# Deformable convolution, causal attention and expert-routed feed-forward on eight images

A Trainium2 kernel in raw Bass, and a series of changes to it. Each change is traced through the code, then its result is given.

The kernel takes eight 32 × 32 images of 64 channels through group normalisation, offset sampling with convolution, attention, and a feed-forward layer whose 32 experts choose tokens. TensorE transposes and multiplies into the eight PSUM banks, ScalarE and VectorE copy the banks out and do the elementwise work, GpSimd normalises and clears, and DMAs move images and intermediate tables. The images are pipelined through per-engine turn functions, and a flag computed from the largest offset selects a slower general path. The functions ending in `_tail` then pool the chosen tokens, run both expert layers and add the results to the tokens. Order between engines comes from hand-placed semaphores, most of them incremented by the producing instruction, and awaited with `wait_ge`.

## The inputs

The reference program's inputs, by name, type and shape:

~~~text
x: float32 [8, 32, 32, 64]
L0_conv_kernel: float32 [3, 3, 64, 64]
L0_conv_bias: float32 [64]
L0_conv_offset_w: float32 [3, 3, 64, 18]
L0_conv_offset_b: float32 [18]
L1_attn_Wq: float32 [64, 64]
L1_attn_bq: float32 [64]
L1_attn_Wk: float32 [64, 64]
L1_attn_bk: float32 [64]
L1_attn_Wv: float32 [64, 64]
L1_attn_bv: float32 [64]
L1_ffn_gate_w: float32 [32, 64]
L1_ffn_gate_b: float32 [32]
L1_ffn_weight1: float32 [32, 65, 256]
L1_ffn_weight2: float32 [32, 257, 64]
~~~

## The kernel

This version passes the check below. Parts that the changes do not touch are left out, as marked.

~~~python
from contextlib import ExitStack
import numpy as np
import concourse.bass as bass
from concourse import mybir
F32 = mybir.dt.float32
BF16 = mybir.dt.bfloat16
I32 = mybir.dt.int32
ALU = mybir.AluOpType
ACT = mybir.ActivationFunctionType
AX = mybir.AxisListType
B, H, W, C = 8, 32, 32, 64
T = H * W
P = 128
NT = T // P
BR = P // W
K = 3
NCH = NT + 1
HALO = 3
PR = 38
OCH = 2 * K * K
HB = 512
E, HID, TOP = 32, 256, 8
GI = P // E
NG = B // GI
LIMIT = 2.0
WIN = 2 * BR
GN_EPS, LN_EPS = 1e-5, 1e-5
NEG = -2.0 ** 43
LOWEST = -2.0 ** 127
ONE = 1
KINDS = 6
PW = BR * W
PIECES = T // PW
REACH = 5
WQ, WK, WV = 0, P, 2 * P
VW = C + 1
WCOLS = WV + 2 * VW
# ... lines 38 to 61 left out
def below(value):
    return max(value, 0) if isinstance(value, int) else value
def at_most(value, most):
    return min(value, most) if isinstance(value, int) else value
def build(nc, dram, out):
    table, at = constants()
    x_blk = dram["x"].rearrange("b (t r) w c -> b (r w) t c", r=BR)
    near = nc.dram_tensor("near", (B, PIECES, K * K, KINDS * PW), F32, kind="Internal").ap()
    images = nc.dram_tensor("images", (B, C, T), F32, kind="Internal").ap()
    shifts = nc.dram_tensor("shifts", (B, P, 2 * P), F32, kind="Internal").ap()
    with ExitStack() as ctx:
        def sb(name, shape, dt=F32):
            return ctx.enter_context(nc.sbuf_tensor(name, shape, dt))
        def sem(name):
            return ctx.enter_context(nc.semaphore(name))
        const = sb("const", [P, table.shape[1]])
        def cst(name):
            return const[:, at[name][0]:at[name][1]]
        tok = sb("tok", [P, B, NT, C])
# ... lines 81 to 83 left out
        psum = ctx.enter_context(nc.psum_tensor("psum", [P, 8, HB], F32))
        ln2 = sb("ln2", [P, B, NT, C])
        logit_rows = sb("logits", [P, NG, T])
        logits = [logit_rows[:, g, :] for g in range(NG)]
        pm = sb("pm", [P, NG, T])
        with ExitStack() as conv:
            def csb(name, shape, dt=F32):
                return conv.enter_context(nc.sbuf_tensor(name, shape, dt))
            def csem(name):
                return conv.enter_context(nc.semaphore(name))
# ... lines 94 to 96 left out
            kbias = csb("kbias", [P, 2])
            prep = Offsets(csb, csem, cst, psum, tok, img, flag, near, images, shifts, x_blk, s_past)
            convolve_and_attend(nc, dram, cst, const, at, psum, tok, x_blk, prep, near, images, shifts, img, flag, kern,
                                kbias, wrow, gate, ln2, logits, pm, s_past, out)
class Offsets:
    def __init__(self, sb, sem, cst, psum, tok, img, flag, near, images, shifts, x_blk, s_past):
        self.cst, self.psum, self.tok, self.img, self.flag = cst, psum, tok, img, flag
        self.near, self.images, self.shifts, self.x_blk, self.s_past = near, images, shifts, x_blk, s_past
        self.ow_pair = sb("ow_pair", [P, K, 32])
# ... lines 106 to 108 left out
        self.tents = sb("tents", [P, 2, KINDS * PW])
        self.st = sb("st", [C, 2, 6])
        self.mv = sb("mv", [C, 2])
        self.gs = sb("gs", [C, 8])
        self.mx = sb("mx", [P, B + 1])
# ... lines 114 to 118 left out
        self.s_near = sem("s_near")
        self.s = {n: sem("p_" + n) for n in ("pad0 x_t raw_lo raw_hi st mv grp gcp vv rs1 rstd nmr pn off_mm off_sb t_raw t_abs "
                                             "t_ok mx m1 m2 m3 m4").split()}
    def bank(self, b):
        return 4 if b == 1 else 0
    def rows(self, b):
        return self.img[0:C, b % 2, HALO:HALO + H, :]
    def half_rows(self, b, h):
        return self.rows(b).rearrange("c (q h r) w -> c q h (r w)", h=2, r=BR)[:, :, h, :]
    def load(self, sync, b):
        sync.dma_start(self.tok[:, b, :, :], self.x_blk[b]).then_inc(self.s_x[min(b, 2)], 16)
    def second_half(self, sync, b):
        sync.wait_ge(self.s["pn"], b + 1)
        sync.dma_start(self.img[C:P, b % 2, HALO - 1:HALO - 1 + H, :], self.rows(b)).then_inc(self.s_up[b % 2], 16)
        sync.dma_start(self.images[b].rearrange("c (h w) -> c h w", w=W), self.rows(b)).then_inc(self.s_img[b % 2], 16)
    def keep_tents(self, sync, b):
        to = self.near[b]
        sync.wait_ge(self.s["off_sb"], b + 1)
        sync.dma_start(self.shifts[b].rearrange("p (h q) -> p h q", h=2), self.offT[:, :, :]).then_inc(self.s_shift[b % 2], 16)
        sync.wait_ge(self.s["t_ok"], b + 1)
        for j in range(4):
            place = to[2 * j:2 * j + 2].rearrange("h a n -> a h n")
            sync.dma_start(place[:, :, PW:], self.tents[32 * j:32 * j + K * K, :, PW:]).then_inc(self.s_near, 16)
            sync.dma_start(place[:, :, 0:PW], self.tents[32 * j + K * K:32 * j + OCH, :, 0:PW]).then_inc(self.s_near, 16)
    def tents_kept(self, eng, b):
        eng.wait_ge(self.s_near, 16 * 8 * (b + 1))
    def to_channels(self, pe, b):
        pe.wait_ge(self.s_x[min(b, 2)], 16 if b < 2 else 16 * (B - 2))
        for q in range(NT // 2):
            ins = pe.transpose(self.psum[:, self.bank(b), q * P:(q + 1) * P],
                               self.tok[:, b, 2 * q:2 * q + 2, :].rearrange("p t c -> p (t c)"), self.cst("ident"))
        ins.then_inc(self.s["x_t"], 1)
    def keep_raw(self, eng, b, h):
        eng.wait_ge(self.s["x_t"], b + 1)
        if b >= 2:
            eng.wait_ge(self.s_img[b % 2], 16 * (b // 2))
        src = self.psum[C * h:C * h + C, self.bank(b), :].rearrange("c (q n) -> c q n", n=P)
        if h == 0:
            eng.activation(self.half_rows(b, h), src, ACT.Copy).then_inc(self.s["raw_lo"], 1)
        else:
            eng.tensor_copy(self.half_rows(b, h), src).then_inc(self.s["raw_hi"], 1)
    def statistics(self, dve, b):
        dve.wait_ge(self.s["raw_lo"], b + 1)
        dve.wait_ge(self.s["raw_hi"], b + 1)
        for n in range(2):
            dve.bn_stats(self.st[:, n, :], self.rows(b)[:, 16 * n:16 * n + 16, :].rearrange("c h w -> c (h w)")
                         ).then_inc(self.s["st"], 1)
        dve.wait_ge(self.s["st"], 2 * b + 2)
        if b > 0:
            dve.wait_ge(self.s["grp"], b)
        dve.bn_aggr(self.mv[:, :], self.st[:, :, :]).then_inc(self.s["mv"], 1)
    def group_place(self, b):
        return self.psum[0:C, self.bank(b) + (1 if b == 1 else 0), 0:3]
    def group_sums(self, pe, b):
        grp = self.group_place(b)
        pe.wait_ge(self.s["mv"], b + 1)
        pe.matmul(grp[:, 0:2], self.cst("same")[0:C, 0:C], self.mv[:, :], start=True, stop=True)
        pe.matmul(grp[:, 2:3], self.cst("diff")[0:C, 0:C], self.mv[:, 0:1], start=True, stop=True).then_inc(self.s["grp"], 1)
    def scales(self, dve, b):
        gs = self.gs
        dve.wait_ge(self.s["grp"], b + 1)
        if b > 0:
            dve.wait_ge(self.s["pn"], b)
        dve.tensor_copy(gs[:, 0:3], self.group_place(b)).then_inc(self.s["gcp"], 1)
        dve.wait_ge(self.s["gcp"], b + 1)
        dve.scalar_tensor_tensor(gs[:, 3:4], gs[:, 2:3], gs[:, 2:3], gs[:, 1:2],
                                 ALU.mult, ALU.add).then_inc(self.s["vv"], 1)
    def normalise(self, pool, b):
        gs = self.gs
        pool.wait_ge(self.s["vv"], b + 1)
        pool.sem_inc(self.s_past, 1)
        pool.tensor_scalar(gs[:, 3:4], gs[:, 3:4], GN_EPS, None, ALU.add).then_inc(self.s["rs1"], 1)
        pool.wait_ge(self.s["rs1"], b + 1)
        pool.tensor_tensor(gs[:, 4:5], gs[:, 3:4], self.cst("half")[0:C, 0:1], ALU.pow).then_inc(self.s["rstd"], 1)
        pool.wait_ge(self.s["rstd"], b + 1)
        pool.tensor_scalar(self.rows(b), self.rows(b), gs[:, 0:1], gs[:, 4:5], ALU.subtract, ALU.mult).then_inc(self.s["pn"], 1)
    def offsets(self, pe, b):
        img, ow_pair, ow_last = self.img, self.ow_pair, self.ow_last
# ... lines 197 to 214 left out
    def leave(self, act, b):
        act.wait_ge(self.s["off_mm"], b + 1)
        if b > 0:
            act.wait_ge(self.s["t_raw"], b)
            act.wait_ge(self.s_shift[(b - 1) % 2], 16 * ((b - 1) // 2 + 1))
            act.wait_ge(self.s["mx"], b)
        act.activation(self.offT[:, :, :], self.psum[:, 0, 0:2 * P].rearrange("p (h q) -> p h q", h=2), ACT.Identity,
                       bias=self.ob[:, 0:1]).then_inc(self.s["off_sb"], 1)
    def distances(self, dve, b):
        kinds = self.cst("kinds").rearrange("p (k n) -> p k n", k=KINDS)
        if b > 0:
            self.tents_kept(dve, b - 1)
# ... lines 227 to 231 left out
        dve.tensor_reduce(self.mx[:, b:b + 1], self.offT[:, :, :], AX.XY, ALU.max,
                          apply_absolute_value=True).then_inc(self.s["mx"], 1)
    def tent(self, act, b, step):
        now = self.tents[:, :, PW:]
        if step == 0:
            act.wait_ge(self.s["t_raw"], b + 1)
            act.activation(now, now, ACT.Abs).then_inc(self.s["t_abs"], 1)
        else:
            act.wait_ge(self.s["t_abs"], b + 1)
            act.activation(now, now, ACT.Relu, bias=1.0, scale=-1.0).then_inc(self.s["t_ok"], 1)
    def largest_of_all(self, dve):
        dve.wait_ge(self.s["mx"], B)
        dve.tensor_reduce(self.mx[:, B:B + 1], self.mx[:, 0:B], AX.X, ALU.max).then_inc(self.s["m1"], 1)
    def largest_in_row(self, pe):
        pe.wait_ge(self.s["m1"], 1)
        pe.transpose(self.psum[0:1, 0, 0:P], self.mx[:, B:B + 1], self.cst("ident")).then_inc(self.s["m2"], 1)
    def largest_shift(self, dve):
        dve.wait_ge(self.s["m2"], 1)
        dve.tensor_reduce(self.mrow[:, 0:1], self.psum[0:1, 0, 0:P].rearrange("p (j c) -> p j c", c=32)[:, :, 0:K * K],
                          AX.XY, ALU.max).then_inc(self.s["m3"], 1)
        dve.wait_ge(self.s["m3"], 1)
        dve.tensor_scalar(self.flag[:, :], self.mrow[:, 0:1], LIMIT, None, ALU.is_ge).then_inc(self.s["m4"], 1)
def convolve_and_attend(nc, dram, cst, const, at, psum, tok, x_blk, prep, near, images, shifts, img, flag, kern, kbias, wrow,
                        gate, ln2, logits, pm, s_past, out):
    ident, mask, fold = cst("ident"), cst("mask"), cst("fold")
    DEEP = 4
    XN = NT * K * K * W
    KX = K * W
    NG4 = B * PIECES
    STG, RING, ZRING = 3, 4, 3
    RROWS = RING * BR
    DIAG = (RROWS + 1) * W
    WN = K * REACH * RROWS * W
    with ExitStack() as ctx:
        def sb(name, shape, dt=F32):
            return ctx.enter_context(nc.sbuf_tensor(name, shape, dt))
        def sem(name):
            return ctx.enter_context(nc.semaphore(name))
# ... lines 270 to 323 left out
        NP = len(pieces)
        def alone(a):
            return isinstance(a, int) and a == B - 1
        def score_bank(t, a):
            return 2 if alone(a) and t % 2 else 4
        def wide(t, a):
            n = (t // 2 + 1) * P
            return psum[:, score_bank(t, a):score_bank(t, a) + 2, 0:n]
        def column(j):
            return (j % 2) * HB + j // 2 * P
        def prob_bank(n, a):
            return 1 if alone(a) and n % 2 else 6
        chunks = [(t, j, min(4, t + 1 - j)) for t in range(NT) for j in range(0, t + 1, 4)]
        NCK = len(chunks)
        of_block = [[n for n, c in enumerate(chunks) if c[0] == t] for t in range(NT)]
        PE_TURN = dict(
# ... lines 340 to 355 left out
        PE_LAST = dict(
# ... lines 357 to 367 left out
        PE_LATE = dict(
# ... lines 369 to 376 left out
        ACT_TURN = dict(
# ... lines 378 to 394 left out
        ACT_LAST = dict(
# ... lines 396 to 405 left out
        ACT_LATE = dict(
# ... lines 407 to 412 left out
        DVE_TURN = dict(
# ... lines 414 to 429 left out
        DVE_LAST = dict(
# ... lines 431 to 441 left out
        DVE_LATE = dict(
# ... lines 443 to 448 left out
        def turn_tables(turn, last, late, b):
            if b < B:
                return turn, turn, turn["n"]
            return last, late, 0
        def stands(at, name, n):
            return at.get(name, -1) == n
        def which(at, name, n):
            return at[name].index(n) if n in at.get(name, ()) else None
        def mix_piece(pe, m, bank, done):
            ks, cs = pieces[m]
            for n, c in enumerate(range(cs.start, cs.stop)):
                width = (ks.stop - ks.start) * K * C
                rhs = kp[:, 0:2, :] if ks.start == 0 else kp[:, 2, :]
                first = BR * c + ks.start
                ins = pe.matmul(psum[:, bank, n * width:(n + 1) * width],
                                img[:, 0, first:first + BR, :].rearrange("c r w -> c (r w)"), rhs,
                                start=True, stop=True)
            ins.then_inc(done, 1)
        def keep_piece(act, m, bank, done):
            ks, cs = pieces[m]
            shape = dict(k=ks.stop - ks.start, c=cs.stop - cs.start)
            n = shape["k"] * shape["c"] * K * C
            act.activation(mix[:, ks, cs, :], psum[:, bank, 0:n].rearrange("p (k c f) -> p k c f", **shape),
                           ACT.Copy).then_inc(done, 1)
        def add_to_tokens(dve, b, done):
            x1 = tok[:, b, :, :].rearrange("p t f -> p (t f)")
            dve.tensor_tensor(x1, psum[:, 3, :], x1, ALU.add).then_inc(done, 1)
        def load_flag(eng):
            return eng.value_load(flag[0:1, 0:1], min_val=0, max_val=1)
        def alive(b):
            return not isinstance(b, int) or 0 <= b < B
        def logit_place(a):
            group, r = divmod(a % B, GI)
            return group, slice(E * r, E * r + E)
        def image(a):
            return a % B
        def load_piece(sync, q):
            b, p = divmod(q, PIECES)
            if p == 0:
                prep.tents_kept(sync, b)
            if q >= STG:
                sync.wait_ge(f["w_ok"], K * (q - STG + 1))
            for kx in range(K):
                taps = near[b, p, K * kx:K * kx + K, :].rearrange("a n -> (a n)").unsqueeze(0)
                sync.dma_start(stage[W * kx:W * kx + W, q % STG].rearrange("p k n q -> p (k n q)"),
                               taps.to_broadcast([W, K * KINDS * PW])).then_inc(s_stage[q % STG], 16)
        def pool_norm(pool, a, before):
            pool.wait_ge(s["ln2"], before)
            norm.gpsimd(pool, tok[:, image(a)], u[:, a % 2, :, 1:], a, s["ln"], s["pv"],
                        ONE + max(a - 1, 0) * (NT // 2), 1)
        def pool_norm2(pool, a, before):
            pool.wait_ge(s["ln"], before)
            norm2.gpsimd(pool, tok[:, image(a)], ln2[:, image(a)], a, s["ln2"], s["xt2"], ONE + a)
        def pool_turn(pool, b):
            if alive(b - 1) and b < B:
                pool_norm(pool, b - 1, ONE + max(b - 2, 0))
            if b == B:
                norm.root(pool, B - 1)
            if alive(b - 2) and b <= B:
                pool_norm2(pool, b - 2, ONE + min(b, B - 1))
            if alive(b) and alive(b + 2):
                prep.normalise(pool, b + 2)
        def column_tents(act, q, step):
            dx = stage[0:KX, q % STG, :, 0, :]
            if step == 0:
                act.wait_ge(s_stage[q % STG], K * 16 * (q // STG + 1))
                act.activation(dx, dx, ACT.Abs, bias=cst("negx")[0:KX, 0:1]).then_inc(f["abs"], 1)
            else:
                act.wait_ge(f["abs"], q + 1)
                act.activation(dx, dx, ACT.Relu, bias=1.0, scale=-1.0).then_inc(f["tx"], 1)
        def keep_rows(act, q):
            act.wait_ge(f["z_mm"], q + 1)
            if q >= ZRING:
                act.wait_ge(f["mm"], 2 * (q - ZRING) + 2)
            act.activation(zring[0:KX, q % ZRING].rearrange("p (s e) f -> p e s f", e=2),
                           psum[0:KX, 0:2, 0:2 * K * C].rearrange("p e (s f) -> p e s f", s=2),
                           ACT.Copy).then_inc(f["z_sb"], 1)
        def conv_leave(act, b, half):
            act.wait_ge(f["mm"], 2 * PIECES * b + (10 if half == 0 else 2 * PIECES))
            if b > 0:
                act.wait_ge(f["xo"], b)
            act.activation(conv_sb[:, half * HB:(half + 1) * HB], psum[:, 2 + half, :], ACT.Identity,
                           bias=kbias[:, 1:2]).then_inc(f["conv_ok"], 1)
        def act_leave(act, a, n):
            t, j, nb = chunks[n]
            if j == 0 and t % 2 == 0:
                act.wait_ge(s["pv"], ONE + a * (NT // 2) + max(0, (t - DEEP) // 2 + 1))
            act.wait_ge(s["pt"], ONE + a * NCK + n + 1)
            act.activation(pT[:, t % DEEP, j * P:(j + nb) * P], psum[:, prob_bank(n, a), 0:nb * P],
                           ACT.Copy).then_inc(s["pe"], 1)
        def keep_channels(act, kept, done):
            act.activation(kept[:, :], psum[:, 0, :], ACT.Copy).then_inc(done, 1)
        def act_attention(act, a, n, at):
            if stands(at, "keys", n):
                act.wait_ge(s["xt"], ONE + a + 1)
                keep_channels(act, keys, s["lnT"])
            if stands(at, "query", n):
                act.wait_ge(s["qk"], ONE + a + 1)
                act.activation(asked[:, 0, :], psum[:, 0, :], ACT.Copy).then_inc(s["q_sb"], 1)
            if which(at, "turned", n) is not None:
                act_leave(act, a, which(at, "turned", n))
# ... lines 550 to 563 left out
            if stands(at, "values", n):
                act.wait_ge(s["pv"], ONE + (a + 1) * (NT // 2))
                act.wait_ge(s["ot"], ONE + a)
                act.activation(oT[:, :], psum[:, 7, :], ACT.Copy).then_inc(s["oT"], 1)
        def act_turn(act, b):
            at, late, past = turn_tables(ACT_TURN, ACT_LAST, ACT_LATE, b)
# ... lines 570 to 594 left out
        def dve_attention(dve, a, n, at):
# ... lines 596 to 616 left out
            if t is not None:
                dve.wait_ge(s["sc"], ONE + a * NT + t + 1)
                dve.tensor_reduce(negmax[:, t:t + 1], wide(t, a), AX.XY, ALU.max, negate=True).then_inc(s["mx"], 1)
            if stands(at, "share", n):
                weighted = psum[:, 6:8, 0:NT // 2 * VW].rearrange("p k (i f) -> p k i f", f=VW)
# ... lines 622 to 643 left out
        def weights(dve, q, ky):
            rows = wring[0:KX, 0:WN].rearrange("p (k d r) -> p k d r", k=K, d=REACH)
            place = slice(q % RING * PW, (q % RING + 1) * PW)
            if ky == 0:
                dve.wait_ge(f["tx"], q + 1)
                if q >= RING:
                    dve.wait_ge(f["mm"], 2 * (q - RING + 1) + 2)
            dve.tensor_tensor(rows[:, ky, :, place], stage[0:KX, q % STG, ky, 1:, :],
                              stage[0:KX, q % STG, ky, 0, :].unsqueeze(1).to_broadcast([KX, REACH, PW]),
                              ALU.mult).then_inc(f["w_ok"], 1)
# ... lines 654 to 682 left out
        def take_shared(pe, user, i):
# ... lines 684 to 686 left out
            if last == "lift":
                pe.wait_ge(prep.s["raw_lo"], j + 1)
                pe.wait_ge(prep.s["raw_hi"], j + 1)
            if last == "groups":
                pe.wait_ge(prep.s["gcp"], j + 1)
# ... lines 692 to 705 left out
        def pe_mask(pe, a, t):
            pe.wait_ge(s["ex"], ONE + a * NT + (max(t - 1, 0) if alone(a) else t))
            if t == 1 and alone(a):
                pe.wait_ge(s["x1"], ONE + a + 1)
# ... lines 710 to 729 left out
        def pe_turn_prob(pe, a, n):
            t, j, nb = chunks[n]
            pe.wait_ge(s["ex"], ONE + a * NT + t + 1)
            if n == 0:
                pe.wait_ge(s["at"], ONE + a)
            if n == 1 and alone(a):
                pe.wait_ge(s["lg_sb"], ONE + a)
            pe.wait_ge(s["pe"], ONE + a * NCK + (max(n - 1, 0) if alone(a) else n))
            for m in range(nb):
                ins = pe.transpose(psum[:, prob_bank(n, a), m * P:(m + 1) * P],
                                   prob[:, t % 2, column(j + m):column(j + m) + P], ident)
            ins.then_inc(s["pt"], 1)
        def pe_values(pe, a, t):
            pe.wait_ge(s["pe"], ONE + a * NCK + of_block[t + 1][-1] + 1)
# ... lines 744 to 752 left out
        def to_channels(pe, tokens, done):
            for q in range(NT // 2):
                ins = pe.transpose(psum[:, 0, q * P:(q + 1) * P],
                                   tokens[:, 2 * q:2 * q + 2, :].rearrange("p t c -> p (t c)"), ident)
            ins.then_inc(done, 1)
# ... lines 758 to 836 left out
        def conv_back(pe, b):
            pe.wait_ge(f["conv_ok"], 2 * b + 2)
            for t in range(NT):
                ins = pe.matmul(psum[:, 3, t * C:(t + 1) * C], conv_sb[:, t * P:(t + 1) * P], fold, start=True, stop=True)
            ins.then_inc(f["xo"], 1)
# ... lines 842 to 870 left out
        def load_experts(sync):
            for name, dst in (("w1", w1), ("w2", w2), ("b2", b2), ("pick", pick)):
                sync.dma_start(dst, dram[name]).then_inc(s_w, 16)
        def fast_path_over(eng):
            eng.wait_ge(s["lg_sb"], ONE + B)
            eng.wait_ge(s["ln2"], ONE + B)
            eng.wait_ge(choice.s_tk, 1)
# ... lines 878 to 906 left out
        def act_again(act):
            fast_path_over(act)
            with act.Fori(0, B) as b:
# ... lines 910 to 918 left out
                with act.Fori(0, NT // 2) as jt:
                    for h in range(2):
# ... lines 921 to 925 left out
                        for k in range(K):
                            for c in range(NCH):
# ... lines 928 to 930 left out
                                act.activation(gT[:, c, :, :].rearrange("p x q -> p (x q)"),
                                               psum[:, 0, 0:K * P], ACT.Copy).then_inc(s["g_ev"], 1)
                        act.wait_ge(s["g_mm"], ONE + (bt + 1) * K)
                        act.activation(conv_sb[C * h:C * h + C, bass.ds(jt * P, P)], psum[0:C, 2, 0:P],
# ... lines 935 to 939 left out
        def dve_again(dve):
            fast_path_over(dve)
            dve.wait_ge(s_again, 16 * (B + 1))
            with dve.Fori(0, B) as b:
# ... lines 944 to 951 left out
                with dve.Fori(0, NT) as t:
# ... lines 953 to 955 left out
                    dve.tensor_tensor(gy, dy.unsqueeze(2).to_broadcast([P, K * K, BR * NCH]),
                                      cst("yall").rearrange("p (t m) -> p t m", t=NT)[:, t, :]
                                      .unsqueeze(1).to_broadcast([P, K * K, BR * NCH]),
                                      ALU.add).then_inc(s["g_yd"], 1)
# ... lines 960 to 1023 left out
        STRIPS = P // E
        NI = E // STRIPS
        w1 = wring[0:C + 1, 0:E * HID].rearrange("p (e f) -> p e f", e=E)
        w2 = flat_stage[:, 0:2 * E * C].rearrange("p (f e c) -> p f e c", f=2, e=E)
        b2 = flat_stage[:, 2 * E * C:2 * E * C + 2 * C]
        pick = flat_stage[:, 2 * E * C + 2 * C:2 * E * C + 2 * C + NG * 2 * P].rearrange("p (g i q) -> p g i q", g=NG, i=2)
        flat_pT = pT.rearrange("p d t -> p (d t)")
        takenT = flat_pT[:, 0:NG * T].rearrange("p (g t q) -> p g t q", g=NG, t=NT)
        h_sb = flat_pT[:, NG * T:NG * T + NI * HID].rearrange("p (i f) -> p i f", i=NI)
        hT = prob.rearrange("p n t -> p (n t)").rearrange("p (i f q) -> p i f q", i=NI, f=2)
        lhs = prep.tents.rearrange("p h n -> p (h n)")[0:C + 1, 0:E * E + 2 * E]
        pooled = oT[:, 0:NG * C]
        outs = keys[:, 0:2 * C].rearrange("p (i c) -> p i c", i=2)
        rows_out = keys[:, 2 * C:4 * C].rearrange("p (g c) -> p g c", g=NG)
        BLOCK = 4 * E + 2 * STRIPS
        s_w = sem("s_w")
        r = {n: sem("r_" + n) for n in "tt tT tV po pS pt pA pV h gelu t hT o out moved rows y xA xD stA stS pad".split()}
        layer1 = psum[:, 0:4, :].rearrange("p a q -> p (a q)").rearrange("p (i q) -> p i q", i=NI)
        ON_ACT, ON_DVE = (2, 3, 6, 7), (0, 1, 4, 5)
        out_tok = out.rearrange("b (t r) w c -> (r w) b t c", r=BR)
        def expert_columns(i2, part, width):
            return lhs[part, i2 * 4 * STRIPS * E:i2 * 4 * STRIPS * E + 4 * BLOCK].rearrange(
                "c (i s) -> c i s", s=BLOCK)[:, :, 0:STRIPS * E].rearrange("c i (j k) -> c i j k", k=E)[:, :, :, width]
        def pooled_columns(g, i2):
            return (expert_columns(i2, slice(0, C), slice(GI * g, GI * g + GI)),
                    psum[0:C, 6 + g, 0:P].rearrange("c (u i j) -> c i j u", u=GI, i=NI)[:, 4 * i2:4 * i2 + 4, :, :])
        def pool_tail(pool):
            prep.tents_kept(pool, B - 1)
            pool.memset(lhs, 0.0).then_inc(r["pad"], 1)
            pool.wait_ge(r["pad"], 1)
            for i2 in range(2):
                pool.memset(expert_columns(i2, slice(C, C + 1), slice(0, B)), 1.0).then_inc(r["pad"], 1)
                pool.wait_ge(r["pad"], 2 + i2)
        def dve_tail(dve):
            dve.wait_ge(s["lg_sb"], ONE + B)
            choice1.largest(dve)
            choice1.mark(dve)
            choice1.taken(dve)
            choice1.share(dve)
            choice1.keep(dve)
            dve.wait_ge(r["tt"], 4)
            dve.tensor_copy(takenT[:, 1, 4:NT, :].rearrange("p t q -> p (t q)"), psum[:, 3, :]).then_inc(r["tV"], 1)
            dve.wait_ge(r["pad"], 3)
            dve.wait_ge(r["pt"], NG)
            for i2 in range(2):
                dst, src = pooled_columns(NG - 1, i2)
                dve.tensor_copy(dst, src).then_inc(r["pV"], 1)
            for n in range(NI // 2):
                dve.wait_ge(r["t"], n + 1)
                dve.tensor_copy(hT[:, 2 * n:2 * n + 2].rearrange("p i f q -> p (i f q)"), psum[:, 4 + n, :]
                                ).then_inc(r["hT"], 1)
            dve.wait_ge(r["o"], 1)
            dve.wait_ge(s_w, 16 * 4)
            dve.tensor_tensor(outs.rearrange("p i c -> p (i c)"), psum[:, 0, 0:2 * C], b2, ALU.add).then_inc(r["out"], 1)
            dve.wait_ge(r["moved"], 1)
            dve.tensor_copy(rows_out.rearrange("p g c -> p (g c)"), psum[:, 1, 0:NG * C]).then_inc(r["rows"], 1)
            for b in ON_DVE:
                dve.wait_ge(r["y"], b // GI + 1)
                x = tok[:, b].rearrange("p t c -> p (t c)")
                dve.tensor_tensor(x, psum[:, b, :], x, ALU.add).then_inc(r["xD"], 1)
        def act_tail(act):
            choice1.exponentials(act)
            act.wait_ge(r["pad"], 3)
            for g in range(NG):
                for half in range(2 - g):
                    act.wait_ge(r["tt"], 2 * g + half + 1)
                    act.activation(takenT[:, g, 4 * half:4 * half + 4, :].rearrange("p t q -> p (t q)"),
                                   psum[:, 2 * g + half, :], ACT.Copy).then_inc(r["tT"], 1)
                act.wait_ge(r["po"], g + 1)
                act.activation(pooled[:, g * C:(g + 1) * C], psum[:, 4 + g, 0:C], ACT.Copy).then_inc(r["pS"], 1)
                for i2 in range(2 if g == 0 else 0):
                    act.wait_ge(r["pt"], 1)
                    dst, src = pooled_columns(0, i2)
                    act.activation(dst, src, ACT.Copy).then_inc(r["pA"], 1)
            for n in range(NI // 2):
                act.wait_ge(r["h"], n + 1)
                act.activation(h_sb[:, 2 * n:2 * n + 2, :], layer1[:, 2 * n:2 * n + 2, :], ACT.Gelu).then_inc(r["gelu"], 1)
            for k, b in enumerate(ON_ACT):
                act.wait_ge(r["y"], b // GI + 1)
                act.activation(tok[:, b].rearrange("p t c -> p (t c)"), psum[:, b, :], ACT.Copy).then_inc(r["xA"], 1)
                if k % 2 == 1:
                    for m in (k - 1, k):
                        act.wait_ge(r["xA"], m + 1)
                        act.dma_start(out_tok[:, ON_ACT[m]], tok[:, ON_ACT[m]]).then_inc(r["stA"], 16)
            act.wait_ge(r["stA"], 16 * len(ON_ACT))
        def sync_tail(sync):
            for k, b in enumerate(ON_DVE):
                sync.wait_ge(r["xD"], k + 1)
                sync.dma_start(out_tok[:, b], tok[:, b]).then_inc(r["stS"], 16)
            sync.wait_ge(r["stS"], 16 * len(ON_DVE))
        def hidden_turned(pe, n):
            pe.wait_ge(r["gelu"], n + 1)
            for i in (2 * n, 2 * n + 1):
                for f in range(2):
                    m = 2 * i + f
                    ins = pe.transpose(psum[:, 4 + m // 4, m % 4 * P:(m % 4 + 1) * P], h_sb[:, i, f * P:(f + 1) * P], ident)
            ins.then_inc(r["t"], 1)
        def tokens_ahead(pe, b):
            pe.matmul(psum[:, b, :], ident, tok[:, b].rearrange("p t c -> p (t c)"), start=True, stop=False,
                      skip_group_check=True)
        def pe_tail(pe):
            pe.wait_ge(s["lg_sb"], ONE + B)
            for g in range(NG):
                pe.wait_ge((choice, choice1)[g].s_tk, 1)
                for t in range(NT):
                    ins = pe.transpose(psum[:, 2 * g + t // 4, t % 4 * P:(t % 4 + 1) * P], pm[:, g, t * P:(t + 1) * P], ident)
                    if t % 4 == 3:
                        ins.then_inc(r["tt"], 1)
                pe.wait_ge(r["tT"], 2 + g)
                if g == 1:
                    pe.wait_ge(r["tV"], 1)
                for t in range(NT):
                    for k in range(GI):
                        ins = pe.matmul(psum[E * k:E * k + E, 4 + g, 0:C], takenT[:, g, t, E * k:E * k + E],
                                        ln2[:, g * GI + k, t, :], start=(t == 0), stop=(t == NT - 1))
                ins.then_inc(r["po"], 1)
                pe.wait_ge(r["pS"], g + 1)
                pe.transpose(psum[0:C, 6 + g, 0:P], pooled[:, g * C:(g + 1) * C], ident).then_inc(r["pt"], 1)
            pe.wait_ge(s_w, 16 * 4)
            pe.wait_ge(r["pA"], 2)
            pe.wait_ge(r["pV"], 2)
            for i in range(NI):
                for j in range(STRIPS):
                    e = STRIPS * i + j
                    ins = pe.matmul(layer1[E * j:E * j + E, i, :], lhs[:, E * e:E * e + E], w1[:, e, :], start=True, stop=True)
                if i % 2 == 1:
                    ins.then_inc(r["h"], 1)
                if i % 2 == 1 and i > 2:
                    hidden_turned(pe, i // 2 - 1)
            tokens_ahead(pe, 2)
            hidden_turned(pe, NI // 2 - 1)
            for i in range(NI):
                if i == NI - 2:
                    tokens_ahead(pe, 3)
                if i % 2 == 0:
                    pe.wait_ge(r["hT"], i // 2 + 1)
                for f in range(2):
                    for j in range(STRIPS):
                        ins = pe.matmul(psum[E * j:E * j + E, 0, i // 4 * C:(i // 4 + 1) * C], hT[:, i, f, E * j:E * j + E],
                                        w2[:, f, STRIPS * i + j, :], start=(i % 4 == 0 and f == 0), stop=(i % 4 == 3 and f == 1))
            ins.then_inc(r["o"], 1)
            tokens_ahead(pe, 6)
            pe.wait_ge(r["out"], 1)
            for g in range(NG):
                for i2 in range(2):
                    ins = pe.matmul(psum[:, 1, g * C:(g + 1) * C], pick[:, g, i2, :], outs[:, i2, :],
                                    start=(i2 == 0), stop=(i2 == 1))
            ins.then_inc(r["moved"], 1)
            tokens_ahead(pe, 7)
            pe.wait_ge(r["rows"], 1)
            for g in range(NG):
                for t in range(NT):
                    for k in range(GI):
                        b = g * GI + k
                        ins = pe.matmul(psum[:, b, t * C:(t + 1) * C], pm[E * k:E * k + E, g, t * P:(t + 1) * P],
                                        rows_out[E * k:E * k + E, g, :], start=(b in ON_DVE), stop=True, skip_group_check=True)
                ins.then_inc(r["y"], 1)
        def flag_set(eng):
            eng.wait_ge(prep.s["m4"], 1)
            return load_flag(eng)
        def unless_near(eng, large, again):
            with eng.If(large < 1):
                eng.nop()
            with eng.Else():
                again(eng)
        with nc.Block() as block:
            @block.sync
            def _(sync):
                for b in range(2):
                    prep.load(sync, b)
                for name, dst in zip(late_names, late):
                    sync.dma_start(dst, dram[name]).then_inc(s_late, 16)
                for b in range(2, B):
                    prep.load(sync, b)
# ... lines 1198 to 1234 left out
            def _(act):
                act.dma_start(const[:, 0:early], dram["const"][:, 0:early]).then_inc(s_const, 16)
                act.dma_start(const[:, early:], dram["const"][:, early:]).then_inc(s_rest, 16)
                for name, dst in zip(soon_names, soon):
                    act.dma_start(dst, dram[name]).then_inc(s_rest, 16)
                act.wait_ge(prep.s["pad0"], 1)
                for b in range(2):
# ... lines 1242 to 1252 left out
                act.wait_ge(s_amm, 1)
                act.activation(wA[:, :], psum[:, 4, 0:P], ACT.Copy, scale=scale).then_inc(s_asb, 1)
                for b in range(B):
                    act_turn(act, b)
# ... lines 1257 to 1286 left out
            def _(pe):
# ... lines 1288 to 1304 left out
                pe.matmul(psum[:, 4, 0:P], wrow[0:C, 0, WQ:WQ + P], wrow[0:C, 0, WK:WK + P],
                          start=True, stop=True).then_inc(s_amm, 1)
                pe.wait_ge(s_asb, 1)
                for b in range(B):
# ... lines 1309 to 1313 left out
class Norm:
    def __init__(self, sb, sem, cst, tag, tmp, s_past):
        self.tmp = tmp
        self.small = sb(tag + "_small", [P, 3, NT])
        self.half = cst("half")
        self.s_past = s_past
        (self.s_sum, self.s_mean, self.s_xc, self.s_sq, self.s_var, self.s_eps,
         self.s_rstd) = (sem(f"{tag}_{n}") for n in ("sum", "mean", "xc", "sq", "var", "eps", "rstd"))
    def sums(self, dve, src, b):
        small = self.small
        dve.tensor_reduce(small[:, 0, :], src, AX.X, ALU.add).then_inc(self.s_sum, 1)
        dve.wait_ge(self.s_sum, b + 1)
        dve.tensor_scalar(small[:, 0, :], small[:, 0, :], -1.0 / C, None, ALU.mult).then_inc(self.s_mean, 1)
    def squares(self, dve, b):
        small = self.small
        dve.wait_ge(self.s_sq, b + 1)
        dve.tensor_reduce(small[:, 1, :], self.tmp[:, 1], AX.X, ALU.add).then_inc(self.s_var, 1)
    def vector(self, dve, tmp, src, dst, b, done, free, uses, skip=0):
        xc, sq, small = tmp[:, 0], tmp[:, 1], self.small
        def spread(x, n=C):
            return x.unsqueeze(2).to_broadcast([P, NT, n])
        dve.wait_ge(self.s_mean, b + 1)
        dve.tensor_tensor(xc, src, spread(small[:, 0, :]), ALU.add).then_inc(self.s_xc, 1)
        dve.wait_ge(self.s_xc, b + 1)
        dve.tensor_tensor(sq, xc, xc, ALU.mult).then_inc(self.s_sq, 1)
# ... lines 1339 to 1343 left out
        dve.wait_ge(free, uses)
        dve.tensor_tensor(dst, xc[:, :, skip:], spread(small[:, 2, :], C - skip), ALU.mult).then_inc(done, 1)
    def root(self, pool, b):
        pool.wait_ge(self.s_eps, b + 1)
        pool.tensor_tensor(self.small[:, 2, :], self.small[:, 2, :], self.half, ALU.pow).then_inc(self.s_rstd, 1)
    def gpsimd(self, pool, src, dst, b, done, free, uses, skip=0):
        xc, sq, small = self.tmp[:, 0], self.tmp[:, 1], self.small
        def spread(x, n=C):
            return x.unsqueeze(2).to_broadcast([P, NT, n])
        pool.wait_ge(self.s_mean, b + 1)
        pool.wait_ge(done, ONE + b)
        pool.sem_inc(self.s_past, 1)
        pool.tensor_tensor(xc, src, spread(small[:, 0, :]), ALU.add).then_inc(self.s_xc, 1)
        pool.wait_ge(self.s_xc, b + 1)
        pool.tensor_tensor(sq, xc, xc, ALU.mult).then_inc(self.s_sq, 1)
# ... lines 1359 to 1364 left out
        pool.wait_ge(free, uses)
        pool.tensor_tensor(dst, xc[:, :, skip:], spread(small[:, 2, :], C - skip), ALU.mult).then_inc(done, 1)
class Choice:
    def __init__(self, sb, sem, tag, logits, pm, work):
        self.logits, self.pm = logits, pm
        self.ex, self.left = work
        self.nmx, self.tsum, self.top = (sb(tag + "_nmx", [P, 1]), sb(tag + "_tsum", [P, 2]),
                                         sb(tag + "_top", [P, TOP]))
        (self.s_top, self.s_mx, self.s_ex, self.s_rep, self.s_flag, self.s_rc,
         self.s_tk) = (sem(f"{tag}_{n}") for n in ("top", "mx", "ex", "rep", "flag", "rc", "tk"))
    def largest(self, dve, run=0):
        dve.max(self.top[:, :], self.logits).then_inc(self.s_top, 1)
        dve.wait_ge(self.s_top, run + 1)
        dve.tensor_scalar(self.nmx[:, :], self.top[:, 0:1], -1.0, None, ALU.mult).then_inc(self.s_mx, 1)
    def exponentials(self, act, run=0):
        act.wait_ge(self.s_mx, run + 1)
        act.activation(self.ex, self.logits, ACT.Exp, bias=self.nmx[:, 0:1],
                       accum_out=self.tsum[:, 0:1]).then_inc(self.s_ex, 1)
    def mark(self, dve, run=0):
        dve.match_replace(self.left, self.top[:, :], self.logits, LOWEST).then_inc(self.s_rep, 1)
    def taken(self, dve, run=0):
        dve.wait_ge(self.s_rep, run + 1)
        dve.tensor_scalar(self.left, self.left, LOWEST / 2, None, ALU.is_lt).then_inc(self.s_flag, 1)
    def share(self, dve, run=0):
        dve.wait_ge(self.s_ex, run + 1)
        dve.reciprocal(self.tsum[:, 1:2], self.tsum[:, 0:1]).then_inc(self.s_rc, 1)
    def keep(self, dve, run=0):
        dve.wait_ge(self.s_rc, run + 1)
        dve.wait_ge(self.s_flag, run + 1)
        dve.scalar_tensor_tensor(self.pm, self.ex, self.tsum[:, 1:2], self.left, ALU.mult, ALU.mult
                                 ).then_inc(self.s_tk, 1)
def lay_out(inputs):
# ... lines 1397 to 1401 left out
    kern = np.tile(f["L0_conv_kernel"].transpose(2, 1, 0, 3).reshape(C, K, K * C), (2, 1, 1))
# ... lines 1403 to 1407 left out
    kbias = np.tile(f["L0_conv_bias"], 2).reshape(P, 1)
# ... lines 1409 to 1432 left out
    return {
# ... lines 1434 to 1442 left out
        "gate": np.concatenate([np.tile(f["L1_ffn_gate_w"].T, (2, 1)),
                                np.tile(f["L1_ffn_gate_b"], P // E)[:, None]], 1),
# ... lines 1445 to 1449 left out
def kernel(**inputs):
    import concourse.bacc as bacc
    from concourse.bass_utils import run_bass_kernel_spmd
    nc = bacc.Bacc("TRN2", target_bir_lowering=False, num_devices=1)
    arrays = {f"in_{k}": np.ascontiguousarray(v) for k, v in lay_out(inputs).items()}
    dram = {k[3:]: nc.dram_tensor(k, a.shape, F32, kind="ExternalInput").ap() for k, a in arrays.items()}
    out = nc.dram_tensor("out", (B, H, W, C), F32, kind="ExternalOutput").ap()
    build(nc, dram, out)
    return run_bass_kernel_spmd(nc, [arrays], core_ids=[0]).results[0]["out"]
~~~

## The check

Each version is built for the chip and then run in the instruction-level simulator with its race detector on. The run must end, and the outputs must be finite and agree with the reference within bounds. A version can fail by a data race (a PSUM bank conflict among them), a semaphore race, a deadlock, NaN or inf, wrong values, a read of memory that it has not written, or a refusal by the build. The simulator fills memory that was never written with NaN and refuses most reads of bytes that still belong to an earlier tile.

## Change 1, to the kernel above

This one passes the check and is taken as given; a later change starts from it.

~~~diff
--- before.py
+++ after.py
@@ -1140,8 +1140,8 @@
                 pe.wait_ge(r["pS"], g + 1)
                 pe.transpose(psum[0:C, 6 + g, 0:P], pooled[:, g * C:(g + 1) * C], ident).then_inc(r["pt"], 1)
             pe.wait_ge(s_w, 16 * 4)
-            pe.wait_ge(r["pA"], 2)
-            pe.wait_ge(r["pV"], 2)
+            pe.wait_ge(r["pA"], NG)
+            pe.wait_ge(r["pV"], NG)
             for i in range(NI):
                 for j in range(STRIPS):
                     e = STRIPS * i + j
~~~

## Change 2, to the kernel above

~~~diff
--- before.py
+++ after.py
@@ -158,9 +158,14 @@
         else:
             eng.tensor_copy(self.half_rows(b, h), src).then_inc(self.s["raw_hi"], 1)
     def statistics(self, dve, b):
-        dve.wait_ge(self.s["raw_lo"], b + 1)
-        dve.wait_ge(self.s["raw_hi"], b + 1)
-        for n in range(2):
+        if b == 0:
+            dve.wait_ge(self.s["x_t"], 1)
+            for h in range(2):
+                dve.bn_stats(self.st[:, h, :], self.psum[C * h:C * h + C, 0, :]).then_inc(self.s["st"], 1)
+        else:
+            dve.wait_ge(self.s["raw_lo"], b + 1)
+            dve.wait_ge(self.s["raw_hi"], b + 1)
+        for n in range(2 if b > 0 else 0):
             dve.bn_stats(self.st[:, n, :], self.rows(b)[:, 16 * n:16 * n + 16, :].rearrange("c h w -> c (h w)")
                          ).then_inc(self.s["st"], 1)
         dve.wait_ge(self.s["st"], 2 * b + 2)
@@ -168,10 +173,14 @@
             dve.wait_ge(self.s["grp"], b)
         dve.bn_aggr(self.mv[:, :], self.st[:, :, :]).then_inc(self.s["mv"], 1)
     def group_place(self, b):
-        return self.psum[0:C, self.bank(b) + (1 if b == 1 else 0), 0:3]
+        return self.psum[0:C, self.bank(b) + (1 if b < 2 else 0), 0:3]
     def group_sums(self, pe, b):
         grp = self.group_place(b)
         pe.wait_ge(self.s["mv"], b + 1)
+        if b == 0:
+            top = self.psum[C:P, 1, 0:3]
+            pe.matmul(top[:, 0:2], self.cst("same")[0:C, 0:C], self.mv[:, :], start=True, stop=True)
+            pe.matmul(top[:, 2:3], self.cst("diff")[0:C, 0:C], self.mv[:, 0:1], start=True, stop=True)
         pe.matmul(grp[:, 0:2], self.cst("same")[0:C, 0:C], self.mv[:, :], start=True, stop=True)
         pe.matmul(grp[:, 2:3], self.cst("diff")[0:C, 0:C], self.mv[:, 0:1], start=True, stop=True).then_inc(self.s["grp"], 1)
     def scales(self, dve, b):
~~~

The change takes image 0's statistics straight from psum bank 0 after x_t, and moves its group sums to bank 1, adding a copy on partitions C:P. Two things are to be checked: whether normalise(pool, 0) still runs only after both keep_raw writes to rows(0), and whether bank 1 is free from group_sums(0) until scales(0) has read group_place(0).

`normalise(pool, 0)` rewrites `rows(0)` in place once `vv` is 1. `vv` follows `gcp`, `grp`, `mv` and `st`, and for image 0 `st` now starts from `dve.wait_ge(self.s["x_t"], 1)`. The waits on `raw_lo` and `raw_hi` that headed this chain are skipped, so the chain no longer puts ACT's write of `half_rows(0, 0)` before the Pool's rewrite. Unless a line left out restores that order it is a fault, but it lies five semaphores downstream.

Bank 1 receives both sets of group sums. `grp` is incremented by the last matmul, and `scales` waits for it before `tensor_copy` reads `group_place(0)`. This handoff holds.

Bank 0 is met first. `bank(0)` is 0, so `keep_raw` with h = 0 has ACT read `psum[0:64, 0, :]` after `x_t`. DVE's first `bn_stats` reads the same 64 partitions after the same `x_t`. Neither waits for the other. The Trainium skill's PSUM page says two engines in one bank and quadrant at once collide, reads against reads included, and that such reads can return wrong data. The two reads race in quadrants 0 and 1.

Verdict: it fails with a data race.

Result: the version failed with a data race.

~~~text
PsumBankConflict: PSUM bank conflict (core 0): Activation READ(psum) and the earlier DVE READ(psum) both use PSUM bank 0, partitions 0-31, and nothing orders them: the earlier instruction is DVE instruction #2 and engine Activation is only synchronized with DVE instructions through #0. Two engines may not access one 2048-byte PSUM bank within the same 32-partition quadrant at the same time, reads included and whether or not their bytes overlap (here partitions 0-63 on DVE and 0-63 on Activation): the bank is one single-ported RAM per partition and the hardware does not arbitrate. On trn2 the NEFF runs to completion and NRT reports TRAINIUM_NC_ERROR_TYPE_PSUM_COLLISION (NRT_EXEC_COMPLETED_WITH_ERR, code 1004), a colliding read can return corrupted data and a colliding Activation or DVE write is mostly dropped; measured for every pairing of a PE write, an Activation read or write and a DVE read or write in one block, clean across quadrants and across banks. Order the two with a semaphore wait, or put them on different banks. (neuron-cc's scheduler fences such pairs, in a pass concourse does not run; Tile serializes the accesses to each PSUM bank.)
[cut]
~~~

## Change 3, to the kernel above

~~~diff
--- before.py
+++ after.py
@@ -1150,11 +1150,10 @@
                     ins.then_inc(r["h"], 1)
                 if i % 2 == 1 and i > 2:
                     hidden_turned(pe, i // 2 - 1)
+            hidden_turned(pe, NI // 2 - 1)
             tokens_ahead(pe, 2)
-            hidden_turned(pe, NI // 2 - 1)
+            tokens_ahead(pe, 3)
             for i in range(NI):
-                if i == NI - 2:
-                    tokens_ahead(pe, 3)
                 if i % 2 == 0:
                     pe.wait_ge(r["hT"], i // 2 + 1)
                 for f in range(2):
@@ -1163,13 +1162,13 @@
                                         w2[:, f, STRIPS * i + j, :], start=(i % 4 == 0 and f == 0), stop=(i % 4 == 3 and f == 1))
             ins.then_inc(r["o"], 1)
             tokens_ahead(pe, 6)
+            tokens_ahead(pe, 7)
             pe.wait_ge(r["out"], 1)
             for g in range(NG):
                 for i2 in range(2):
                     ins = pe.matmul(psum[:, 1, g * C:(g + 1) * C], pick[:, g, i2, :], outs[:, i2, :],
                                     start=(i2 == 0), stop=(i2 == 1))
             ins.then_inc(r["moved"], 1)
-            tokens_ahead(pe, 7)
             pe.wait_ge(r["rows"], 1)
             for g in range(NG):
                 for t in range(NT):
~~~

The change runs the last hidden_turned before tokens_ahead(2), moves tokens_ahead(3) ahead of the second-layer loop, and issues tokens_ahead(7) before the wait on r["out"]. Two things are to be checked: whether the r["gelu"] waits cover ACT's last reads of psum banks 2 and 3 before they are overwritten, and whether the r["hT"] waits cover DVE's read of bank 7 before tokens_ahead(7).

`NI` is 32 // 4 = 8, and `layer1` spreads eight blocks of 256 columns over banks 0 to 3, so blocks 2n and 2n + 1 fill bank n. ACT's Gelu number n reads bank n and then increments `r["gelu"]`. The last `hidden_turned(pe, NI // 2 - 1)` has n = 3 and waits for `r["gelu"]` at 4, which ACT reaches only after reading bank 3. Both `tokens_ahead(pe, 2)` and `tokens_ahead(pe, 3)` now follow that wait, so both banks have been read.

`hidden_turned` number n fills bank 4 + n, and DVE's copy number n empties it and increments `r["hT"]`. The second-layer loop waits for 1, 2, 3 and 4 at i = 0, 2, 4 and 6. The wait for 4 covers bank 7, and it precedes `tokens_ahead(pe, 7)`.

The early sums also survive. From `tokens_ahead(pe, 2)` to the closing matmuls PE writes only banks 0 and 1 besides the token banks, and a start flag clears one bank's bits. `r["o"]` is incremented before the wait on `r["out"]`, so DVE can proceed.

Verdict: it passes the check.

Result: the version passed the check.

## Change 4, on top of change 1

~~~diff
--- before.py
+++ after.py
@@ -1150,11 +1150,10 @@
                     ins.then_inc(r["h"], 1)
                 if i % 2 == 1 and i > 2:
                     hidden_turned(pe, i // 2 - 1)
+            hidden_turned(pe, NI // 2 - 1)
             tokens_ahead(pe, 2)
-            hidden_turned(pe, NI // 2 - 1)
+            tokens_ahead(pe, 3)
             for i in range(NI):
-                if i == NI - 2:
-                    tokens_ahead(pe, 3)
                 if i % 2 == 0:
                     pe.wait_ge(r["hT"], i // 2 + 1)
                 for f in range(2):
@@ -1163,13 +1162,13 @@
                                         w2[:, f, STRIPS * i + j, :], start=(i % 4 == 0 and f == 0), stop=(i % 4 == 3 and f == 1))
             ins.then_inc(r["o"], 1)
             tokens_ahead(pe, 6)
+            tokens_ahead(pe, 7)
             pe.wait_ge(r["out"], 1)
             for g in range(NG):
                 for i2 in range(2):
                     ins = pe.matmul(psum[:, 1, g * C:(g + 1) * C], pick[:, g, i2, :], outs[:, i2, :],
                                     start=(i2 == 0), stop=(i2 == 1))
             ins.then_inc(r["moved"], 1)
-            tokens_ahead(pe, 7)
             pe.wait_ge(r["rows"], 1)
             for g in range(NG):
                 for t in range(NT):
~~~

The change reorders pe_tail: the last hidden_turned comes first, tokens_ahead(2) and tokens_ahead(3) follow it before the second-layer loop, and tokens_ahead(7) follows tokens_ahead(6). Two things are to be checked: whether psum bank 7 has been copied to hT before tokens_ahead(7) writes it, and whether ACT's Gelu has finished with layer1 in banks 2 and 3 before tokens_ahead writes them.

Bank 7 is filled by `hidden_turned` with n = 3, whose four transposes have m = 12 to 15 and go to bank 4 + m // 4. DVE's loop waits for `r["t"]` at n + 1, copies bank 4 + n into `hT` and increments `r["hT"]`, so the fourth increment marks bank 7 as read. In the second-layer loop PE waits for `i // 2 + 1` at each even i, and at i = 6 that is 4. `tokens_ahead(pe, 7)` stands after the loop and therefore after DVE's copy.

ACT's Gelu n covers `layer1[:, 2 * n:2 * n + 2, :]`, two blocks of 256 columns, which is exactly bank n. Its fourth increment of `r["gelu"]` follows the read of bank 3. `hidden_turned(pe, NI // 2 - 1)` waits for 4 and now precedes both token matmuls, so banks 2 and 3 are free.

Images 2, 3, 6 and 7 are not in `ON_DVE`, so their closing matmuls have start false and add to these tokens. The other matmuls in between write banks 0 and 1, and their start flags leave other banks' bits alone. `tokens_ahead` contains no wait, and ACT's Gelu waits for `r["h"]`, whose fourth increment precedes the moved `hidden_turned`, so the reordering blocks nothing.

Verdict: it passes the check.

Result: the version passed the check.
